# A change to a kernel

A Trainium2 kernel in raw Bass. Each change is traced through the code before it is run; then its result is given, and at the end why.

## The inputs

The reference program's inputs, by name, type and shape:

~~~text
x: float32 [1250, 512]
src: int32 [41250]
dst: int32 [41250]
edge_attr_20: float32 [41250, 20]
edge_attr_3: float32 [41250, 3]
edge_weight: float32 [41250]
L0_gnn_W_in2f_s: float32 [128, 128]
L0_gnn_W_in2f_v: float32 [128, 128]
L0_gnn_Wf1: float32 [20, 128]
L0_gnn_bf1: float32 [128]
L0_gnn_Wf2: float32 [128, 768]
L0_gnn_bf2: float32 [768]
L0_gnn_W1_s: float32 [256, 128]
L0_gnn_W1_v: float32 [256, 128]
L0_gnn_W2_s: float32 [128, 128]
L0_gnn_W2_v: float32 [128, 128]
L0_ffn_Wg: float32 [512, 8]
L0_ffn_W1: float32 [8, 512, 1024]
L0_ffn_b1: float32 [8, 1024]
L0_ffn_W2: float32 [8, 1024, 512]
L0_ffn_b2: float32 [8, 512]
~~~

## The kernel

This version passes the check below. Parts that the changes do not touch are left out, as marked.

~~~python
import math
from contextlib import ExitStack
import numpy as np
import concourse.bass as bass
from concourse import mybir
from concourse.alu_op_type import AluOpType as ALU
F32 = mybir.dt.float32
I32 = mybir.dt.int32
BF16 = mybir.dt.bfloat16
F16 = mybir.dt.float16
ACT = mybir.ActivationFunctionType
AX = mybir.AxisListType
P = 128
NODES, HID, FDIM, EDGES, RBF = 1250, 512, 128, 41250, 20
BLOCKS = 10
BP = NODES // BLOCKS
BUCKETS = 20
WIDE = 64
NCOLS = -(-EDGES // P)
PADDED = NCOLS * P
# ... lines 21 to 28 stand in the diff
def by_scalar(n):
    return n % 9 % 2 == 1
def by_pool(n):
    return n >= 8 * BESIDE and n % 9 in (4, 8)
OFFERED = [n for n in range(NCOLS) if by_pool(n)]
TURNS = [n for n in range(NCOLS) if by_scalar(n)]
POSITIVE = len(TURNS)
LEAST = 46
FRACTION = 7
SIGN = 256
# ... lines 39 to 44 stand in the diff
GRING = 6
# ... lines 46 to 52 stand in the diff
MAGIC = 12582912.0
INVALID = 64.0
EPS = 1e-5
LOG2 = math.log(2.0)
Y0 = 1.0 / math.sqrt(4.0 * math.pi)
Y1 = math.sqrt(3.0 / (4.0 * math.pi))
EXPERTS, FFN = 8, 1024
CAP = max(NODES * 2 // EXPERTS, 1)
RCH = 3
ROWS = (128, 120, 64)
ROW_AT = (0, 128, 248)
HTAIL = ROWS[2]
HALVES = 2
RANKS = CAP + HTAIL
HK, FK = HID // P, FFN // P
SEARCH, UNROLL = 15, 5
TOK = 6
W_A, W_Q, W_D, W_B = range(4)
P_A, P_D, P_Q, P_B, PRODS = 0, 1, 4, 5, 8
SUM_A, SUM_D0, SUM_C0, SUM_B = 0, 1, 4, 7
SUMS = 8 * BP
class Chain:
    def __init__(self, eng, sem, n=0):
        self.eng, self.sem, self.n = eng, sem, n
    def add(self, ins):
        self.n += 1
        ins.then_inc(self.sem, 1)
    def wait(self):
        self.eng.wait_ge(self.sem, self.n)
    def __call__(self, ins):
        self.add(ins)
        self.wait()
def hold(eng, semaphore, value, passed):
    eng.wait_ge(semaphore, value)
    eng.sem_inc(passed, 1)
def build(nc, x, src, rec_in, w_s, w_v, wf1, bf1, wf2, bf2, w1s, w1v, w2s, w2v,
          wg, wu, bu, wd, bd, out):
    ctx = ExitStack()
    with ctx:
        def sb(name, shape, dtype=F32):
            return ctx.enter_context(nc.sbuf_tensor(name, shape, dtype))
        def sem(name):
            return ctx.enter_context(nc.semaphore(name))
        table_d = nc.dram_tensor("table_d", [NODES, HID], F32, kind="Internal").ap()
# ... lines 97 to 105 left out
        sums = region_s[:, 0:BUCKETS * HID]
        sums_t = region_u[:, 0:BLOCKS * SUMS]
        x1 = region_x[0:BP, :].rearrange("p (t h) -> p t h", t=BLOCKS)
        def by_bucket(flat):
            return flat.rearrange("p (b j) -> p b j", b=BUCKETS)
        masks = region_x[:, 0:BUCKETS * NCOLS // 2].bitcast(BF16)
        at_planes = BUCKETS * NCOLS // 2
        planes = region_x[:, at_planes:at_planes + PLANES * NCOLS].rearrange("p (k j) -> p k j", k=PLANES)
        target, local, bucket, bad = (planes[:, k, :] for k in range(PLANES))
        scan = region_r[:, 0:BUCKETS * NCOLS]
        at_slots = OH_RING * TILES // 2
# ... lines 117 to 120 left out
        gath = sb("gath", [P, GRING, HID])
        prod = sb("prod", [P, PRING, PRODS, FDIM])
        squares = prod[:, 2:4, :, :].rearrange("p a b c -> p (a b c)")[:, 0:4 * NCOLS].rearrange("p (k j) -> p k j", k=4)
        oneh = sb("oneh", [P, PRING, 4, WIDE])
        recs = sb("recs", [P, RING, QUAD, REC])
        rec_t = sb("rec_t", [P, RING, P])
        h_t = sb("h_t", [P, RING, QUAD * P])
        soft = sb("soft", [P, 2, QUAD * P])
# ... lines 129 to 134 left out
        parts = [h_flat[:, k * TILES:(k + 1) * TILES] for k in range(2)]
        cnt, before, total, off, ends, tiles, upto, base, row_at = (
            h_flat[:, k * BUCKETS:(k + 1) * BUCKETS] for k in range(9))
        at_map = 9 * BUCKETS
        bucket_le = h_flat[:, at_map:at_map + TCOLS * BUCKETS].rearrange("p (k b) -> p k b", k=TCOLS)
# ... lines 140 to 143 left out
        iota_i = sb("iota_i", [P, TILES], I32)
# ... lines 145 to 150 left out
        wf1_sb = sb("wf1_sb", [P, QUAD, FDIM])
# ... lines 152 to 174 left out
        inv_i = sb("inv_i", [P, TILES], I32)
# ... lines 176 to 184 left out
        ps_c = PS[:, 5, 0:2 * BUCKETS]
        ps_inv = PS[:, 1, 0:TILES]
# ... lines 187 to 196 left out
        pool_passed = sem("pool_passed")
# ... lines 198 to 234 left out
        recs_in = [sem(f"recs_in{r}") for r in range(RING)]
        rows_in = [sem(f"rows_in{g}") for g in range(GRING)]
        rec_t_ready = sem("rec_t_ready")
# ... lines 238 to 245 left out
        prod_ready = sem("prod_ready")
# ... lines 247 to 291 left out
        prod_f = prod[:, :, :, :].rearrange("p a b c -> p (a b c)")
# ... lines 293 to 336 left out
        with nc.Block() as block:
            @block.sync
            def _(sp):
# ... lines 340 to 342 left out
                for to, of in ((w_in[:, 0, :], w_s), (w_in[:, 1, :], w_v),
                               *((wf1_sb[k * REC:k * REC + RBF, k, :], wf1) for k in range(QUAD)),
                               (wf2_raw, wf2[:, 0:4 * FDIM]),
                               (bf2_raw, bf2.rearrange("(a n) -> a n", a=1)[:, 0:4 * FDIM].to_broadcast(
# ... lines 347 to 365 left out
                sp.dma_start(by_bucket(sums), c_rep[:, :].unsqueeze(1).to_broadcast([P, BUCKETS, HID])).then_inc(s_zero, 16)
                sp.dma_start(bu_raw[:, :], bu.rearrange("e (k f) -> (e k) f", f=P)).then_inc(s_bu, 16)
                for t in range(0, BLOCKS, 2):
                    sp.wait_ge(prod_ready, 8 * QUAD + 2 * QUAD * t)
                    sp.dma_start(x1[:, t:t + 2, :], x.rearrange("(p t) h -> p t h", t=BLOCKS)[:, t:t + 2, :]
                                 ).then_inc(s_x1, 16)
                for part in range(2 * PARTS):
                    sp.wait_ge(prod_ready, (32 + 3 * part) * QUAD)
                    (load_up, load_down)[part // PARTS](sp, 1, 1, part % PARTS)
            @block.gpsimd
            def _(pool):
                link = Chain(pool, s_pool)
                nc.gpsimd.iota(iota_i[:, :], pattern=[[1, TILES]], base=0, channel_multiplier=0).then_inc(s_const, 1)
# ... lines 379 to 399 left out
                def directions():
# ... lines 401 to 408 left out
                    link(nc.gpsimd.tensor_tensor(vec, vec, out_.unsqueeze(2).to_broadcast([P, NCOLS, 3]), ALU.mult))
# ... lines 410 to 412 left out
                def weights():
                    pool.wait_ge(s_small, 16 * (11 + QUAD))
# ... lines 415 to 417 left out
                    def by_parts(out_, raw):
                        for to, at, f in ((W_A, 0, Y0), (W_Q, half, Y1), (W_B, 1, Y1 / math.sqrt(3.0)),
                                          (W_D, half + 1, Y0)):
                            link(nc.gpsimd.tensor_scalar(out_[:, to, :], raw[:, at:at + half - 1:2], f, None, ALU.mult))
                    by_parts(wf2_sb, wf2_raw)
                    by_parts(crow, bf2_raw)
                    link(nc.gpsimd.tensor_scalar(b1col[:, 1:2], b1col[:, 0:1], -1.0, None, ALU.mult))
                    link(nc.gpsimd.tensor_scalar(b1col[:, 2:3], b1col[:, 0:1], LOG2, None, ALU.subtract))
                    link(nc.gpsimd.tensor_scalar(b1rep[:, :], ones[:, 0:96], b1col[:, 2:3], None, ALU.mult))
                    link(nc.gpsimd.tensor_scalar(w2s_x[:, EXPERTS:], w2_sb[:, 0, :], 1.0 / math.sqrt(FDIM), None, ALU.mult))
                    link(nc.gpsimd.tensor_scalar(w2v_g[:, 0:FDIM], w2_sb[:, 1, :],
                                                 1.0 / math.sqrt(FDIM * 2 * FDIM), None, ALU.mult))
                    link(nc.gpsimd.memset(c_sb[:, :], 0.0))
                    link(nc.gpsimd.memset(ones_c[:, :], 1.0))
                    pool.sem_inc(s_cps, 1)
                def split_constants():
                    pool.wait_ge(s_cps, 3)
                    link(nc.gpsimd.tensor_tensor(crow, crow, c_raw.rearrange("p (k f) -> p k f", k=4), ALU.add))
                    for n in range(3):
                        link(nc.gpsimd.tensor_copy(cpart, crow))
                        link(nc.gpsimd.tensor_copy(c_sb[32 * n:32 * n + 1, :],
                                                   cpart[32 * n:32 * n + 1].rearrange("p k f -> p (k f)")))
                        link(nc.gpsimd.tensor_tensor(crow, crow, cpart, ALU.subtract))
                    pool.sem_inc(s_wready, 1)
                weights()
                lengths()
                directions()
                split_constants()
                def offered_one_hots():
                    pool.wait_ge(i_name, 1)
                    for n in OFFERED:
                        j = column(n)
                        pool.wait_ge(i_done, n - OH_RING + 1)
                        nc.gpsimd.tensor_scalar(slot_oh[:, n % OH_RING, :], iota_h[:, 0:P], bucket[:, j:j + 1],
                                                name[:, j:j + 1], ALU.is_equal, ALU.mult).then_inc(i_hot, 1)
                offered_one_hots()
                pool.wait_ge(s_table, 16 * (BLOCKS // 2))
                def gather_record(t):
                    q, k = t // QUAD, t % QUAD
                    if q >= RING:
                        hold(pool, prod_ready, t - RING * QUAD + 1, pool_passed)
                        pool.wait_ge(ohy_ready, t - RING * QUAD + 1)
                    nc.gpsimd.indirect_dma_start(
                        out=recs[:, q % RING, k, :], out_offset=None, in_=rec_d,
                        in_offset=bass.IndirectOffsetOnAxis(ap=inv_i[:, t:t + 1], axis=0)).then_inc(recs_in[q % RING], 16)
# ... lines 463 to 469 stand in the diff
                        out=gath[:, t % GRING, :], out_offset=None, in_=table_d,
                        in_offset=bass.IndirectOffsetOnAxis(
                            ap=recs[:, q % RING, k, R_DST:R_DST + 1].bitcast(I32), axis=0)).then_inc(rows_in[t % GRING], 16)
                pool.wait_ge(s_recd, 32)
                hold(pool, i_ready, 1, pool_passed)
# ... lines 475 to 482 stand in the diff
            def _(act):
                def evacuate_x(t):
                    act.wait_ge(s_xt, t + 1)
                    nc.scalar.copy(prod[:, t % 2, 0:4, 0:BP],
                                   PS[:, 2 + t % 2, 0:4 * BP].rearrange("p (k n) -> p k n", k=4)).then_inc(s_xte, 1)
                def evacuate_table(t):
                    act.wait_ge(s_tab, t + 1)
                    nc.scalar.copy(tab_sb[0:BP, t, :], PS[0:BP, 6 + t % 2, :]).then_inc(s_tabe, 1)
                def distance(m):
                    j = column(TURNS[m])
                    if m == 0:
                        act.wait_ge(i_name, 1)
                    if m >= FAR:
                        act.wait_ge(i_slot, m - FAR + 1)
                    nc.scalar.activation(far[:, m % FAR, :], iota_h[:, 0:P], ACT.Abs, bias=bucket[:, j:j + 1],
                                         scale=-1.0).then_inc(i_far, 1)
                def slot_one_hot(m):
                    n = TURNS[m]
                    j = column(n)
                    act.wait_ge(i_far, m + 1)
                    if n >= OH_RING:
                        act.wait_ge(i_done, n - OH_RING + 1)
                    nc.scalar.activation(slot_oh[:, n % OH_RING, :], far[:, m % FAR, :], ACT.Relu, bias=name[:, j:j + 1],
                                         scale=minus_name[:, j:j + 1]).then_inc(i_slot, 1)
                def slot_columns(first, last):
                    turns = range(scalars_until(first), scalars_until(last))
                    for m in turns:
                        distance(m)
                        if m > turns[0]:
                            slot_one_hot(m - 1)
                    slot_one_hot(turns[-1])
                act.wait_ge(s_x, 16)
                for t in range(BLOCKS):
                    nc.scalar.activation(tab_sb[0:BP, t, :], x_sb[0:BP, t, :], ACT.Copy, scale=-1.0 / HID,
                                         accum_out=x_stat[0:BP, 0, t:t + 1]).then_inc(s_mean, 1)
                for t in range(BLOCKS):
                    act.wait_ge(s_mean, t + 1)
                    nc.scalar.activation(tab_sb[0:BP, t, :], x_sb[0:BP, t, :], ACT.Square, bias=x_stat[0:BP, 0, t:t + 1],
                                         accum_out=x_stat[0:BP, 1, t:t + 1]).then_inc(s_mean, 1)
                act.wait_ge(s_var, 1)
                nc.scalar.activation(rstd[0:BP, 1, :], rstd[0:BP, 0, :], ACT.Sqrt).then_inc(s_rt, 1)
                act.wait_ge(s_norm, 1)
                for t in range(BLOCKS):
# ... lines 526 to 534 left out
                        nc.scalar.activation(squares[:, 0, :], squares[:, 3, :], ACT.Sqrt).then_inc(s_rt, 1)
                    slot_columns(BESIDE * t, BESIDE * t + BESIDE // 2)
                    evacuate_table(t)
                    if t + 2 < BLOCKS:
                        evacuate_x(t + 2)
                    slot_columns(BESIDE * t + BESIDE // 2, BESIDE * (t + 1))
                slot_columns(BESIDE * BLOCKS, NCOLS)
                nc.scalar.preload_act_table_set("natural_log_exp_and_others")
                act.wait_ge(s_wready, 2)
                act.wait_ge(s_cps, 4)
                act.wait_ge(s_zero, 16)
                nc.scalar.copy(c_rep[:, :], ps_d).then_inc(s_cps, 1)
                act.wait_ge(i_done, NCOLS)
                act.wait_ge(s_fold, 1)
                nc.scalar.copy(w_t.rearrange("p k f -> p (k f)"), ps_fold).then_inc(s_folded, 1)
                act.wait_ge(s_fold, 2)
                nc.scalar.copy(fold[:, FDIM:FDIM + 5 * EXPERTS], ps_fold[:, 0:5 * EXPERTS]).then_inc(s_folded, 1)
                act.wait_ge(s_fold, 3)
                for n in range(2):
                    at = n * (FDIM + 3 * EXPERTS)
                    nc.scalar.copy(w12[:, n, :, EXPERTS:],
                                   ps_fold[:, at:at + FDIM].unsqueeze(1).to_broadcast([P, 3, FDIM]))
                    nc.scalar.copy(w12[:, n, :, 0:EXPERTS],
                                   ps_fold[:, at + FDIM:at + FDIM + 3 * EXPERTS].rearrange("p (i e) -> p i e", i=3)
                                   ).then_inc(s_folded, 1)
                act.wait_ge(s_folded, 4)
                def size_of_z(q):
                    act.wait_ge(m1_done, q + 1)
                    nc.scalar.activation(soft[:, 0, :], ps_h, ACT.Abs, bias=b1col[:, 0:1]).then_inc(soft_chain, 1)
                def exp_of_z(q):
                    act.wait_ge(soft_chain, 2 * q + 1)
                    nc.scalar.activation(soft[:, 0, :], soft[:, 0, :], ACT.Exp, scale=-1.0).then_inc(soft_chain, 1)
                def log_of_z(q, first=False):
                    act.wait_ge(soft_chain, 2 * q + 2)
                    if not first:
                        act.wait_ge(h_ready, q)
                    nc.scalar.activation(soft[:, 1, :], soft[:, 0, :], ACT.Ln, bias=1.0).then_inc(ln_ready, 1)
                def scaled_one_hots(t, r, k, slot):
                    act.wait_ge(oh_ready, t + 1)
                    for i in range(3):
                        last = nc.scalar.activation(oneh[:, slot, 1 + i, :], oneh[:, slot, 0, :], ACT.Copy,
                                                    scale=recs[:, r, k, R_VEC + i:R_VEC + i + 1])
                    last.then_inc(ohy_ready, 1)
# ... lines 578 to 598 stand in the diff
                for r in range(RING):
                    step(r, r, first=r == 0)
                with act.Fori(1, BODIES) as i:
                    for r in range(RING):
                        step(i * RING + r, r)
                for q in range(BODIES * RING, QUADS):
                    step(q, q % RING, left=QUADS - 1 - q)
            @block.vector
            def _(dve):
                link = Chain(dve, s_v)
                def newton_rsqrt(out_, v, root, tmp):
                    link(nc.vector.reciprocal(out_, root))
                    link(nc.vector.tensor_tensor(tmp, out_, out_, ALU.mult))
                    link(nc.vector.tensor_tensor(tmp, tmp, v, ALU.mult))
                    link(nc.vector.tensor_scalar(tmp, tmp, -0.5, 1.5, ALU.mult, ALU.add))
                    link(nc.vector.tensor_tensor(out_, out_, tmp, ALU.mult))
                def rounded(out_, in_, scale, shift):
                    link(nc.vector.tensor_scalar(out_, in_, scale, shift, ALU.mult, ALU.add))
                    link(nc.vector.tensor_scalar(out_, out_, MAGIC, None, ALU.add))
                    link(nc.vector.tensor_scalar(out_, out_, MAGIC, None, ALU.subtract))
                tail = slice(NCOLS - TAIL, NCOLS)
                def count_edges():
                    link(nc.vector.tensor_copy(target, src_i))
                    rounded(local, target, 1.0 / BUCKETS, -0.475)
                    link(nc.vector.scalar_tensor_tensor(out=bucket, in0=local, scalar=-float(BUCKETS), in1=target,
                                                        op0=ALU.mult, op1=ALU.add))
                    link(nc.vector.tensor_scalar(bad[:, tail], target[:, tail], NODES - 0.5, INVALID, ALU.is_ge, ALU.mult))
                    link(nc.vector.tensor_tensor(bucket[:, tail], bucket[:, tail], bad[:, tail], ALU.add))
                    for b in range(BUCKETS):
                        link.add(nc.vector.tensor_scalar(by_bucket(masks)[:, b, :], bucket, float(b), None, ALU.is_equal))
                    link.wait()
                    link(nc.vector.tensor_tensor_scan(scan, masks, masks, 0.0, ALU.add, ALU.bypass))
                    link(nc.vector.tensor_copy(ends, by_bucket(scan)[:, :, NCOLS - 1]))
                    link.add(nc.vector.tensor_copy(cnt[:, 0:1], ends[:, 0:1]))
                    link.add(nc.vector.tensor_tensor(cnt[:, 1:], ends[:, 1:], ends[:, :-1], ALU.subtract))
                    link.wait()
                    dve.sem_inc(s_tot, 1)
                def place_buckets():
                    dve.wait_ge(s_base, 1)
                    link(nc.vector.tensor_copy(h_flat[:, BUCKETS:3 * BUCKETS], ps_c))
                    rounded(tiles, total, 1.0 / P, 0.498)
                    link(nc.vector.tensor_tensor_scan(upto, tiles, tiles, 0.0, ALU.add, ALU.bypass))
                    link(nc.vector.tensor_tensor(base, upto, tiles, ALU.subtract))
# ... lines 642 to 645 left out
                def pick_places():
                    at = by_bucket(scan)
                    for b in range(BUCKETS):
# ... lines 649 to 670 left out
                def map_tiles():
                    link(nc.vector.tensor_copy(tile_f[:, 0], tile_i[:, :]))
                    link(nc.vector.tensor_tensor(bucket_le, tile_f[:, 0].unsqueeze(2).to_broadcast([P, TCOLS, BUCKETS]),
                                                 upto.unsqueeze(1).to_broadcast([P, TCOLS, BUCKETS]), ALU.is_ge))
                    link(nc.vector.tensor_reduce(tile_f[:, 1], bucket_le, AX.X, ALU.add))
                    link(nc.vector.tensor_scalar(tile_f[:, 1], tile_f[:, 1], BUCKETS - 1.0, float(HID), ALU.min, ALU.mult))
                    dve.sem_inc(s_map, 1)
                def node_logits():
                    def over_experts(column):
                        return column.unsqueeze(2).to_broadcast([BP, BLOCKS, EXPERTS])
                    link(nc.vector.tensor_tensor(base_lg[:, :, :], ps_lg, over_experts(rstd[0:BP, 1, :]), ALU.mult))
                    dve.wait_ge(s_folded, 2)
                    link(nc.vector.tensor_tensor(mean_lg[:, :, :], cs[0:BP].unsqueeze(1).to_broadcast([BP, BLOCKS, EXPERTS]),
                                                 over_experts(x_stat[0:BP, 0, :]), ALU.mult))
                    link(nc.vector.tensor_tensor(base_lg[:, :, :], base_lg[:, :, :], mean_lg[:, :, :], ALU.subtract))
                def column_one_hots(n):
# ... lines 687 to 689 left out
                    last = nc.vector.tensor_scalar(tile_oh[:, slot, :], iota_h[:, 0:TILES], target[:, j:j + 1], None,
                                                   ALU.is_equal)
                    if not by_scalar(n) and not by_pool(n):
                        last = nc.vector.tensor_scalar(slot_oh[:, slot, :], iota_h[:, 0:P], bucket[:, j:j + 1],
                                                       name[:, j:j + 1], ALU.is_equal, ALU.mult)
                    last.then_inc(i_oh, 1)
                def read_names():
                    part, at = parts[0].bitcast(I32), parts[1].bitcast(I32)
                    bits = ps_inv.bitcast(I32)
                    link(nc.vector.tensor_scalar(part, bits, 23 - FRACTION, (1 << FRACTION) - 1, ALU.logical_shift_right,
                                                 ALU.bitwise_and))
                    link(nc.vector.tensor_scalar(at, bits, 23, None, ALU.logical_shift_right))
                    link(nc.vector.scalar_tensor_tensor(out=parts[0], in0=part, scalar=float(NCOLS), in1=at,
                                                        op0=ALU.mult, op1=ALU.add))
                    link(nc.vector.tensor_scalar(parts[1], at, float(SIGN), float(POSITIVE - SIGN), ALU.is_ge, ALU.mult))
                    link(nc.vector.tensor_tensor(parts[0], parts[0], parts[1], ALU.add))
                    link(nc.vector.tensor_scalar(inv_i[:, :], parts[0], 1.0 - LEAST, 0.0, ALU.add, ALU.max))
                link(nc.vector.memset(wf1_sb[:, :, :], 0.0))
                dve.sem_inc(s_wready, 1)
                dve.wait_ge(s_src, 16)
                count_edges()
                dve.sem_inc(s_local, 1)
                dve.wait_ge(s_const, 8)
                link(nc.vector.tensor_copy(iota_f[:, :], iota_i[:, 0:WIDE]))
                link(nc.vector.tensor_scalar(name_i, name_i, 23 - FRACTION, None, ALU.logical_shift_left))
                link(nc.vector.tensor_copy(iota_h[:, 0:TILES], iota_i[:, :]))
                node_variance()
                place_buckets()
                node_scales()
                pick_places()
                split_places()
                map_tiles()
                for j in range(NCOLS):
                    column_one_hots(j)
                    if j == 3 * BESIDE:
                        dve.wait_ge(s_rt, 2)
                        nc.vector.reciprocal(squares[:, 1, :], squares[:, 0, :]).then_inc(s_recip, 1)
                dve.wait_ge(s_mapped, 1)
                link(nc.vector.tensor_copy(map_i[:, :], PS[0:1, 4, 0:TCOLS * P]))
                dve.wait_ge(i_done, NCOLS)
                read_names()
                dve.sem_inc(i_ready, 1)
                dve.wait_ge(s_zero, 16)
                node_logits()
                def hidden(q, r):
# ... lines 735 to 746 stand in the diff
                                            rec[:, R_W:R_W + 1], ALU.is_equal, ALU.mult).then_inc(oh_ready, 1)
                def products(t, r, k, slot, body):
                    g, turn = (QUAD * r + k) % GRING, (QUAD * r + k) // GRING
                    s, v = gath[:, g, 0:FDIM], gath[:, g, FDIM:].rearrange("p (i f) -> p i f", i=3)
                    w = ps_w[slot].rearrange("p (k f) -> p k f", k=4)
                    dve.wait_ge(rows_in[g], body * 32 + 16 * turn + 16)
# ... lines 753 to 763 stand in the diff
                    if not first:
                        dve.wait_ge(flushed, t)
                    block = sums[:, bass.ds(at, HID)]
# ... lines 767 to 791 stand in the diff
                transpose_records(0, 0)
                hidden(0, 0)
                transpose_records(1, 0)
                for r in range(RING):
                    step(r, r, 0, first=r == 0)
                with dve.Fori(1, BODIES) as i:
                    for r in range(RING):
# ... lines 799 to 805 stand in the diff
                pe.wait_ge(s_tot, 1)
                nc.tensor.matmul(ps_c[:, 0:BUCKETS], lower[:, :], cnt, start=True, stop=True)
                nc.tensor.matmul(ps_c[:, BUCKETS:2 * BUCKETS], ones[:, :], cnt, start=False, stop=True,
                                 skip_group_check=True).then_inc(s_base, 1)
                for b in range(BUCKETS):
                    pe.wait_ge(s_pick, b + 1)
                    last = nc.tensor.matmul(ps_place, ident[:, :], by_bucket(scan)[:, b, :], start=b == 0,
                                            stop=b == BUCKETS - 1)
                last.then_inc(s_place, 1)
                def transpose_x(t):
                    pe.wait_ge(s_xn, t + 1)
                    if t >= 2:
                        pe.wait_ge(s_xte, t - 1)
                    for k in range(4):
                        cols = x_sb[0:BP, t, 0:FDIM] if k == 0 else x_sb[0:BP, t, FDIM + k - 1:HID:3]
                        last = nc.tensor.transpose(PS[:, 2 + t % 2, k * BP:(k + 1) * BP], cols, ident[0:BP, 0:BP])
                    last.then_inc(s_xt, 1)
                def table_block(t):
                    pe.wait_ge(s_xte, t + 1)
                    pe.wait_ge(i_name, 1)
                    for k in range(4):
                        nc.tensor.matmul(ps_lg[:, t, :], prod[:, t % 2, k, 0:BP], wg_sb[:, k, :], start=k == 0, stop=k == 3,
                                         skip_group_check=True)
                    if t >= 2:
                        pe.wait_ge(s_tabe, t - 1)
                    for k in range(4):
                        last = nc.tensor.matmul(PS[0:BP, 6 + t % 2, k * FDIM:(k + 1) * FDIM],
                                                prod[:, t % 2, k, 0:BP], w_in[:, min(k, 1), :],
                                                start=k == 0, stop=k == 3, skip_group_check=True)
                    last.then_inc(s_tab, 1)
                def add_column(n):
                    slot = n % OH_RING
                    pe.wait_ge(i_oh, n + 1)
                    if by_scalar(n):
                        pe.wait_ge(i_slot, scalars_until(n) + 1)
                    if by_pool(n):
                        pe.wait_ge(i_hot, OFFERED.index(n) + 1)
                    nc.tensor.matmul(ps_inv, slot_oh[:, slot, :], tile_oh[:, slot, :], start=n == 0, stop=n == NCOLS - 1
                                     ).then_inc(i_done, 1)
                transpose_x(0)
                transpose_x(1)
                pe.wait_ge(s_cps, 1)
                nc.tensor.matmul(ps_d[0:96, :], b1rep[:, :], wf2_sb[:, :, :].rearrange("p k f -> p (k f)"),
                                 start=True, stop=True).then_inc(s_cps, 1)
# ... lines 850 to 875 left out
                                     start=True, stop=True)
                    for k in range(4):
                        nc.tensor.matmul(ps_fold[:, 3 * EXPERTS:4 * EXPERTS], ones[:, :], wg_sb[:, k, :], start=False,
                                         stop=k == 3, skip_group_check=True)
                    nc.tensor.matmul(ps_fold[:, 4 * EXPERTS:5 * EXPERTS], w_t[:, 2, :], wg_sb[:, 0, :], start=False,
                                     stop=True, skip_group_check=True).then_inc(s_fold, 1)
                    pe.wait_ge(s_folded, 2)
                    for n in range(2):
                        at = n * (FDIM + 3 * EXPERTS)
                        last = nc.tensor.matmul(ps_fold[:, at:at + FDIM + 3 * EXPERTS], w_t[:, n, :], w2v_g,
                                                start=n == 0, stop=True, skip_group_check=True)
                    last.then_inc(s_fold, 1)
                fold_weights()
                def first_layer(q, r):
                    pe.wait_ge(rec_t_ready, q + 1)
                    for k in range(QUAD):
                        to = ps_h.rearrange("p (k g e) -> p k g e", k=QUAD, g=QUAD)[:, :, k, :]
                        last = nc.tensor.matmul(to, wf1_sb[:, k, :], rec_t[:, r, :],
                                                start=k == 0, stop=k == QUAD - 1, skip_group_check=True)
                    last.then_inc(m1_done, 1)
                def second_layer(q, r, k, slot):
                    pe.wait_ge(h_ready, q + 1)
                    pe.wait_ge(seeded, QUAD * q + k + 1)
                    nc.tensor.matmul(ps_w[slot], h_t[:, r, k * P:(k + 1) * P],
                                     wf2_sb[:, :, :].rearrange("p k f -> p (k f)"),
                                     start=False, stop=True, skip_group_check=True).then_inc(w_ready, 1)
                def sum_tile(t, slot, bank, first=False):
                    pe.wait_ge(prod_ready, t + 1)
                    pe.wait_ge(ohy_ready, t + 1)
                    if not first:
                        pe.wait_ge(flushed, t - SRING + 1)
                    def plain(half):
                        return nc.tensor.matmul(
                            PS[0:WIDE, bank, half * 2 * FDIM:(half + 1) * 2 * FDIM], oneh[:, slot, 0, :],
                            prod[:, slot, 2 * half:2 * half + 2, :].rearrange("p k f -> p (k f)"),
                            start=half == 0, stop=half == 1, skip_group_check=True)
                    def scaled(i):
                        to = PS[WIDE:P, bank, :].rearrange("p (k f) -> p k f", k=4)[:, i:4:3 - i, :]
                        return nc.tensor.matmul(to, oneh[:, slot, 1 + i, :],
                                                prod[:, slot, P_Q:P_B + i + 1:1 + i, :],
                                                start=i == 0, stop=i == 2, skip_group_check=True)
                    scaled(0)
                    plain(0)
# ... lines 919 to 930 stand in the diff
                for r in range(RING):
                    step(r, r, 0)
                with pe.Fori(1, BODIES) as i:
                    for r in range(RING):
                        step(i * RING + r, r, i)
                for q in range(BODIES * RING, QUADS):
                    step(q, q % RING, q // RING, left=QUADS - 1 - q)
        def take_sums(copy, b, bank):
            n = -(-(NODES - b) // BUCKETS)
            at = b % BLOCKS * SUMS
            to = sums_t[:, at:at + SUMS].rearrange("p (g k n) -> p g k n", g=2, k=4)[:, :, :, b // BLOCKS:b // BLOCKS + 2 * n - 1:2]
            return copy(to, PS[:, bank, :].rearrange("p (k g n) -> p g k n", k=4, g=2)[:, :, :, 0:n])
        with nc.Block() as block:
            @block.sync
            def _(sp):
                for part in range(2 * PARTS):
                    sp.wait_ge(n_c, -(-(part + 1) * FFN // SUMS))
                    (load_up, load_down)[part // PARTS](sp, 0, 0, part % PARTS)
                sp.wait_ge(n_x1, BLOCKS)
                sp.dma_start(out.rearrange("(p t) h -> p t h", t=BLOCKS), x1).then_inc(s_out0, 16)
                sp.wait_ge(n_xn, BLOCKS)
                sp.dma_start(xn_d.rearrange("(p t) h -> p t h", t=BLOCKS), xn).then_inc(s_xnd, 16)
            @block.gpsimd
            def _(pool):
                nc.gpsimd.iota(tok_i[:, 0, :], pattern=[[0, BLOCKS]], base=0, channel_multiplier=1).then_inc(g_tok, 1)
                nc.gpsimd.iota(tok_i[:, 1, :], pattern=[[1, BLOCKS]], base=0, channel_multiplier=0).then_inc(g_tok, 1)
                link = Chain(pool, g_tok, 2)
                link(nc.gpsimd.memset(tok[:, :, :, :], 0.0))
                for k in range(2):
                    link(nc.gpsimd.tensor_copy(tok[:, :, :, k], tok_i[:, k, :].unsqueeze(1).to_broadcast(
                        [BP, EXPERTS, BLOCKS])))
                pool.wait_ge(g_pr, 2)
                link(nc.gpsimd.tensor_copy(rest[:, :, :], probs[:, :, :].rearrange("p t e -> p e t")))
                for k in range(2, 5):
                    link(nc.gpsimd.tensor_copy(tok[:, :, :, k], rest[:, :, :]))
                    if k < 4:
                        link(nc.gpsimd.tensor_tensor(rest[:, :, :], rest[:, :, :], tok[:, :, :, k], ALU.subtract))
                pool.sem_inc(g_list, 1)
            @block.scalar
            def _(act):
                def scalar_part(t):
                    z = PS[:, 2 + t % 2, 0:BP]
                    act.wait_ge(n_b, t + 1)
# ... lines 974 to 1005 left out
            def _(dve):
                link = Chain(dve, s_v2)
                def over_experts(column):
                    return column.unsqueeze(2).to_broadcast([BP, BLOCKS, EXPERTS])
# ... lines 1010 to 1032 left out
                link(nc.vector.tensor_copy(rsel[:, :].rearrange("k (t e) -> k t e", e=EXPERTS),
                                           ident[0:EXPERTS, 0:EXPERTS].unsqueeze(1).to_broadcast(
# ... lines 1035 to 1045 left out
                link(nc.vector.tensor_tensor(mean_lg[:, :, :], cs[0:BP].unsqueeze(1).to_broadcast([BP, BLOCKS, EXPERTS]),
# ... lines 1047 to 1067 left out
                link(nc.vector.tensor_tensor(probs[:, :, :], probs[:, :, :], red[:, 1, :].unsqueeze(2).to_broadcast(
# ... lines 1069 to 1076 left out
                def search_step(i):
                    nc.vector.tensor_tensor(cand[:, 0, :], thr[:, :].to_broadcast([GE, 4]), adds,
# ... lines 1079 to 1184 left out
        with nc.Block() as block:
            @block.sync
            def _(sp):
                def biases(e, slot):
                    sp.dma_start(bd_sb[:, slot, :], bd[bass.ds(e, 1), :].to_broadcast([P, HID])).then_inc(w_bd[slot], 16)
                    for n in range(HALVES):
                        sp.dma_start(bd_half[n * HTAIL:(n + 1) * HTAIL, slot, :],
                                     bd[bass.ds(e, 1), n * HID // 2:(n + 1) * HID // 2].to_broadcast([HTAIL, HID // 2])
# ... lines 1193 to 1207 left out
            def _(pool):
# ... lines 1209 to 1211 left out
                def gather(e, slot):
                    pool.wait_ge(f_tx, 4 * e + 4)
                    hold(pool, l_idx, e + 1, pool_passed)
# ... lines 1215 to 1219 left out
                def add_rows(e, slot):
                    for c in range(RCH):
                        hold(pool, f_y, RCH * e + c + 1 + 6, pool_passed)
# ... lines 1223 to 1266 left out
            def _(dve):
# ... lines 1268 to 1295 left out
                def biased(e, slot, body):
                    dve.wait_ge(w_bd[slot], 16 * (1 + HALVES) * body + 16 * (1 + HALVES))
# ... lines 1298 to 1321 left out
            def _(pe):
# ... lines 1323 to 1325 left out
                def transpose_rows(e, slot, body, k):
                    if k == 0:
                        for c in range(RCH):
                            pe.wait_ge(f_rows[slot][c], 16 * body + 16)
# ... lines 1330 to 1344 left out
                def layer_one(e, slot, body, ahead):
                    pe.wait_ge(w_up[slot], 16 * PARTS * body + 16 * PARTS)
# ... lines 1347 to 1355 left out
                def layer_two(e, slot, body):
                    pe.wait_ge(w_dn[slot], 16 * PARTS * body + 16 * PARTS)
# ... lines 1358 to 1372 left out
                def expert(e, slot, body, ahead, listed=True):
                    layer_one(e, slot, body, ahead)
                    if listed:
                        list_of(e + 2)
                    layer_two(e, slot, body)
# ... lines 1378 to 1386 left out
def kernel(x, src, dst, edge_attr_20, edge_attr_3, edge_weight, L0_gnn_W_in2f_s, L0_gnn_W_in2f_v,
# ... lines 1388 to 1392 left out
    rec_in[:EDGES, 0:RBF] = np.asarray(edge_attr_20)
    rec_in[:EDGES, R_W] = np.asarray(edge_weight)
    rec_in[:EDGES, R_VEC:R_VEC + 3] = np.asarray(edge_attr_3)
    rec_in[EDGES:, R_VEC:R_VEC + 3] = 1.0
    rec_in[:EDGES, R_DST] = np.asarray(dst).astype(np.int32).view(np.float32)
    rec_in = rec_in.reshape(NCOLS, P, REC).transpose(1, 0, 2)
    targets = np.full(PADDED, 4000, np.int32)
    targets[:EDGES] = np.asarray(src)
# ... lines 1401 to 1414 left out
~~~

## The check

Each version is built for the chip and then run in the instruction-level simulator with its race detector on. The run must end, and the outputs must be finite and agree with the reference within bounds. A version can fail by a data race, a semaphore race, a deadlock, NaN or inf, wrong values, a read of memory that it has not written, or a refusal by the build. The simulator fills memory that was never written with NaN and refuses most reads of bytes that still belong to an earlier tile.

## Change 1, to the kernel above

~~~diff
--- before.py
+++ after.py
@@ -21,8 +21,10 @@
 TAIL = -(-(PADDED - EDGES) // P)
 PLANES = 4
 QUAD = 4
-TILES = -(-((EDGES + BUCKETS * (P - 1)) // P) // QUAD) * QUAD
+USED = (EDGES + BUCKETS * (P - 1)) // P
+TILES = -(-USED // QUAD) * QUAD
 QUADS = TILES // QUAD
+LAST = USED - QUAD * (QUADS - 1)
 TCOLS = -(-TILES // P)
 OH_RING = 32
 BESIDE = 12
@@ -39,6 +41,8 @@
 FAR = 4
 def scalars_until(n):
     return sum(by_scalar(c) for c in range(n))
+def tiles_of(left):
+    return QUAD if left >= 1 else LAST
 def column(n):
     return scalars_until(n) if by_scalar(n) else POSITIVE + n - scalars_until(n)
 RING = 3
@@ -46,7 +50,7 @@
 PRING = 4
 SRING = 3
 SUM_BANKS = (0, 1, 7)
-BODIES = QUADS // RING
+BODIES = (QUADS - RING) // RING
 REC = 32
 PARTS = 4
 R_W, R_VEC, R_LOCAL, R_DST = 20, 21, 24, 25
@@ -463,7 +467,7 @@
                 def gather_source(t):
                     q, k = t // QUAD, t % QUAD
                     if k == 0:
-                        hold(pool, recs_in[q % RING], 16 * QUAD * (q // RING + 1), pool_passed)
+                        hold(pool, recs_in[q % RING], 16 * QUAD * (q // RING) + 16 * tiles_of(QUADS - 1 - q), pool_passed)
                     if t >= GRING:
                         hold(pool, s_done, 2 * (t - GRING + 1), pool_passed)
                     nc.gpsimd.indirect_dma_start(
@@ -475,8 +479,8 @@
                 pool.wait_ge(s_wready, 2)
                 for t in range(GRING):
                     gather_record(t)
-                for t in range(TILES):
-                    if t + GRING < TILES:
+                for t in range(USED):
+                    if t + GRING < USED:
                         gather_record(t + GRING)
                     gather_source(t)
             @block.scalar
@@ -578,21 +582,23 @@
                 def seed(t, slot):
                     act.wait_ge(prod_ready, t - PRING + 1)
                     nc.scalar.copy(ps_w[slot], c_rep[:, :]).then_inc(seeded, 1)
-                def step(q, r, left=2, first=False):
+                def step(q, r, left=RING, first=False):
                     nxt, t = (r + 1) % RING, QUAD * q + QUAD
-                    if not first:
+                    n = tiles_of(left)
+                    if not first and n == QUAD:
                         seed(t - 1, 3)
-                    for k in range(3):
+                    for k in range(min(n, 3)):
                         scaled_one_hots(t - QUAD + k, r, k, k)
                     if left >= 1:
                         seed(t, 0)
-                    scaled_one_hots(t - 1, r, 3, 3)
+                    if n == QUAD:
+                        scaled_one_hots(t - 1, r, 3, 3)
                     if left >= 1:
                         size_of_z(q + 1)
                         exp_of_z(q + 1)
                         log_of_z(q + 1)
-                        seed(t + 1, 1)
-                        seed(t + 2, 2)
+                        for k in range(1, min(tiles_of(left - 1), 3)):
+                            seed(t + k, k)
                 size_of_z(0)
                 exp_of_z(0)
                 log_of_z(0, first=True)
@@ -735,12 +741,12 @@
                     dve.wait_ge(ln_ready, q + 1)
                     nc.vector.scalar_tensor_tensor(out=h_t[:, r, :], in0=ps_h, scalar=b1col[:, 1:2],
                                                    in1=soft[:, 1, :], op0=ALU.max, op1=ALU.add).then_inc(h_ready, 1)
-                def transpose_records(r, body):
-                    dve.wait_ge(recs_in[r], 16 * QUAD * body + 16 * QUAD)
+                def transpose_records(r, body, n=QUAD):
+                    dve.wait_ge(recs_in[r], 16 * QUAD * body + 16 * n)
                     nc.vector.transpose(rec_t[:, r, :], recs[:, r].rearrange("p k c -> p (k c)")).then_inc(rec_t_ready, 1)
-                def one_hot(t, r, k, slot, body, first=False):
+                def one_hot(t, r, k, slot, body, first=False, n=QUAD):
                     rec = recs[:, r, k, :]
-                    dve.wait_ge(recs_in[r], 16 * QUAD * body + 16 * QUAD)
+                    dve.wait_ge(recs_in[r], 16 * QUAD * body + 16 * n)
                     if not first:
                         dve.wait_ge(s_done, 2 * t - 2 * PRING + 2)
                     nc.vector.tensor_scalar(oneh[:, slot, 0, :], iota_f[:, :], rec[:, R_LOCAL:R_LOCAL + 1],
@@ -753,11 +759,10 @@
                     dve.wait_ge(w_ready, t + 1)
                     nc.vector.tensor_tensor(prod[:, slot, P_A:P_Q + 1:P_Q - P_A, :], w[:, W_A:W_Q + 1, :],
                                             s.unsqueeze(1).to_broadcast([P, 2, FDIM]), ALU.mult)
-                    nc.vector.tensor_tensor(prod[:, slot, P_D:P_D + 3, :],
-                                            w[:, W_D:W_D + 1, :].to_broadcast([P, 3, FDIM]), v, ALU.mult)
-                    nc.vector.tensor_tensor(prod[:, slot, P_B:P_B + 3, :],
-                                            w[:, W_B:W_B + 1, :].to_broadcast([P, 3, FDIM]), v, ALU.mult
-                                            ).then_inc(prod_ready, 1)
+                    nc.vector.tensor_tensor(
+                        prod[:, slot, :, :].rearrange("p (g k) f -> p g k f", g=2)[:, :, 1:4, :],
+                        w[:, W_D:W_B + 1, :].unsqueeze(2).to_broadcast([P, 2, 3, FDIM]),
+                        v.unsqueeze(1).to_broadcast([P, 2, 3, FDIM]), ALU.mult).then_inc(prod_ready, 1)
                 def flush(t, bank, first=False):
                     at = dve.value_load(map_i[0:1, bass.ds(t, 1)], min_val=0, max_val=(BUCKETS - 1) * HID)
                     dve.wait_ge(s_done, 2 * t + 2)
@@ -767,25 +772,29 @@
                     nc.vector.tensor_tensor(block, block, PS[:, bank, :], ALU.add).then_inc(flushed, 1)
                 def flush_of(q, r, k, first=False):
                     flush(QUAD * q + k, SUM_BANKS[(QUAD * r + k) % SRING], first=first)
-                def step(q, r, body, left=2, first=False):
+                def step(q, r, body, left=RING, first=False):
                     nxt, nbody, t = (r + 1) % RING, body + (r + 1) // RING, QUAD * q
+                    here, then = tiles_of(left), tiles_of(left - 1)
                     products(t, r, 0, 0, body)
                     if not first:
                         flush_of(q - 1, (r - 1) % RING, 3)
-                    one_hot(t + 3, r, 3, 3, body, first=first)
-                    for k in range(1, QUAD):
+                    if here == QUAD:
+                        one_hot(t + 3, r, 3, 3, body, first=first)
+                    for k in range(1, here):
                         products(t + k, r, k, k, body)
                     flush_of(q, r, 0, first=first)
                     if left >= 1:
-                        one_hot(t + QUAD, nxt, 0, 0, nbody)
+                        one_hot(t + QUAD, nxt, 0, 0, nbody, n=then)
                         hidden(q + 1, nxt)
+                    if here < QUAD:
+                        return
                     flush_of(q, r, 1)
                     if left >= 1:
-                        one_hot(t + QUAD + 1, nxt, 1, 1, nbody)
+                        one_hot(t + QUAD + 1, nxt, 1, 1, nbody, n=then)
                     if left >= 2:
-                        transpose_records((r + 2) % RING, body + (r + 2) // RING)
+                        transpose_records((r + 2) % RING, body + (r + 2) // RING, n=tiles_of(left - 2))
                     flush_of(q, r, 2)
-                    if left >= 1:
+                    if left >= 1 and then == QUAD:
                         one_hot(t + QUAD + 2, nxt, 2, 2, nbody)
                 for k in range(3):
                     one_hot(k, 0, k, k, 0, first=True)
@@ -799,7 +808,7 @@
                         step(i * RING + r, r, i)
                 for q in range(BODIES * RING, QUADS):
                     step(q, q % RING, q // RING, left=QUADS - 1 - q)
-                flush_of(QUADS - 1, (QUADS - 1) % RING, 3)
+                flush_of(QUADS - 1, (QUADS - 1) % RING, LAST - 1)
             @block.tensor
             def _(pe):
                 pe.wait_ge(s_const, 8)
@@ -919,12 +928,13 @@
                     scaled(1)
                     plain(1).then_inc(s_done, 1)
                     scaled(2).then_inc(s_done, 1)
-                def step(q, r, body, left=2):
-                    for k in range(QUAD):
+                def step(q, r, body, left=RING):
+                    here = tiles_of(left)
+                    for k in range(here):
                         second_layer(q, r, k, k)
                         if k == 2 and left >= 1:
                             first_layer(q + 1, (r + 1) % RING)
-                    for k in range(QUAD):
+                    for k in range(here):
                         sum_tile(QUAD * q + k, k, SUM_BANKS[(QUAD * r + k) % SRING],
                                  first=isinstance(q, int) and q == 0 and k < SRING)
                 first_layer(0, 0)
~~~

### Trace

1. Hunks, in order.
- Constants: USED, TILES, LAST are split; TILES keeps its formula.
- `tiles_of(left)` is new.
- BODIES changes.
- GpSimd: `gather_source`'s hold on `recs_in`; record and row loops end at USED.
- ScalarE `step`: seeds and scaled one-hots of a short last quad (`seeded`, `ohy_ready`, `ps_w`).
- VectorE: `transpose_records` and `one_hot` take n (`recs_in`).
- VectorE `products`: two multiplies become one over `prod` planes 1-3 and 5-7.
- VectorE `step`: short quad, early return; the last flush uses LAST-1.
- TensorE `step`: `here` tiles instead of QUAD.

2. Constants. 41250 + 20*127 = 43790, and 43790 // 128 = 342 = USED. TILES = 344, QUADS = 86, LAST = 342 - 340 = 2. Can an edge lie in tile 342 or 343? The sum of ceil(cnt/128) over 20 buckets is at most floor((41250 + 20*127)/128) = 342, so every occupied tile is below 342. Dropping the last two drops no edge.

3. BODIES = 83 // 3 = 27. The loop `Fori(1, BODIES)` with three steps covers q = 3 to 80; the unrolled tail covers q = 81 to 85 with left = 4, 3, 2, 1, 0. The first three steps and the loop use left = 3, for which `tiles_of(left)`, `tiles_of(left - 1)` and `tiles_of(left - 2)` are all 4. The largest looped q, 80, has five quads behind it, so those answers are right. Step 83 has left 2, and `tiles_of(0)` = 2 correctly describes quad 85. With the old count of 28 that step would sit in the loop; the new count takes it out.

4. Record gathers. `gather_record` is issued for t = 0 to 5, then t + 6 while below 342, the last being 341 at loop t = 335. Quad 85 uses slot 85 % 3 = 1. Quads 1, 4, ..., 82 are 28 quads and leave `recs_in[1]` at 28*64 = 1792; tiles 340 and 341 bring 1824. `gather_source(340)` holds for 64*28 + 32 = 1824, which is reached. For quad 84, slot 0 and 28 earlier quads, it holds for 1792 + 64 = 1856, which four gathers give. The VectorE waits for quad 85 use body 28: in step 83, r = 2, body 27, (r + 2) // 3 = 1 gives 28 and n = 2; in step 84, r = 0 and nxt = 1 keep 28. Both are 1824.

5. Does `transpose_records` of quad 85 read something unwritten? It reads all of `recs[:, 1]`, of which k = 2, 3 now keep records of tiles 330 and 331. Those bytes were written by earlier gathers counted in the 1792, and no later DMA writes them. Thus the operand is finite old data, already ordered. The resulting columns of `h_t` for k = 2, 3 are computed but no `second_layer` uses them. The old records' index bits meet the zeros of `wf1_sb`, as with the other records' index bits.

6. ScalarE. In step 84, left = 1, n = 4, t = 340: seed(339,3), scaled one-hots 336 to 338, seed(340,0), scaled one-hot 339, the three softplus instructions of quad 85, then `range(1, min(2, 3))` gives seed(341,1). In step 85 n = 2: scaled one-hots 340 and 341 only, and seed(343,3) is skipped. The order of seeds stays by tile, so `seeded` reaches 342, which is TensorE's last wait, 4*85 + 1 + 1. A middle step, q = 40, gives the old sequence: seeds 163, 164, 165, 166.

7. VectorE steps. Step 84: products 336, flush 335, one_hot 339, products 337 to 339, flush 336, one_hot 340, hidden(85), flush 337, one_hot 341, no transpose, flush 338, no one_hot 342. Step 85: products 340, flush 339, no one_hot 343, products 341, flush 340, return. The final call flushes 4*85 + 1 = 341. Flush numbers run without a gap, and each `flushed` wait at t has exactly t earlier flushes. `oh_ready` ends at 342, matching ScalarE's wait t + 1 = 342. The bank for tile 341 is `SUM_BANKS[(4*1 + 1) % 3]` = bank 7 in both `flush_of` and TensorE's `sum_tile`.

8. TensorE. Step 84 issues `second_layer` for four tiles and `first_layer(85)` at k == 2; its `rec_t_ready` wait of 86 is met by the two opening transposes plus steps 0 to 83. Step 85 issues two second layers and two sums. `sum_tile(341)` waits `flushed` >= 339, meaning tile 338 is out of bank 7; VectorE does flush 338 at the end of step 84. `s_done` ends at 684, the final flush's 2*341 + 2. Is there a cycle? `products` 341 needs `w_ready` 342, which needs seed 341, which needs `prod_ready` >= 338, reached in step 84. Row gather 341 needs `s_done` >= 2*336 = 672, from tile 335. No wait looks forward.

9. `rows_in` for t = 340: g = 4, turn 0, body 28, wait 28*32 + 16 = 912. Tiles with t % 6 = 4 up to 340 number 57, and 57*16 = 912. For 341, g = 5 and the same count holds. The `sp` waits on `prod_ready` reach at most (32 + 21)*4 = 212, below 342.

10. The merged multiply. `prod[:, slot]` as (g k) with k 1:4 is planes 1, 2, 3 and 5, 6, 7, that is P_D..P_D+2 and P_B..P_B+2. `w[:, W_D:W_B + 1]` is planes 2 and 3; broadcast over i, g = 0 takes W_D and g = 1 takes W_B, with v repeated over g. The values equal the removed pair's. Is a three-free-dimension operand legal? The Trainium skill's page on DVE scalar operands names the tensor_tensor layout as three 3-D patterns, and its SBUF page counts partitions apart in `num_active_channels`; the shape [P, 2, 3, 128] fits exactly. The PSUM page allows VectorE one tensor input in PSUM: `w` is that one, v is in SBUF.

11. Signalling of `products`: the removed instruction had no increment; the merged one carries `prod_ready`, still one per tile and issued last after the plane 0 and 4 multiply. Readers and the next seed still wait on it. Planes 0/4 and the rest are disjoint.

12. Weighing. No wait exceeds what is produced, no skipped tile holds edges, and the product planes match. The riskiest new access is the full-slot transpose of quad 85 over two old records; it closes on the 1792 already counted in `recs_in[1]` and on no consumer of those columns. The residual doubt is the builder's handling of the four-dimension operands and waits in unprinted lines. The forecast is a pass.

Verdict before the run: it passes the check (chance of passing: 88 in 100).

### Result

The version passed the check. It also gave the right result on a Trainium2 chip.

## Why change 1 passed

A near version failed with a data race:

~~~text
RaceCondition: Single-core race (core 0)
READ(recs) without proper synchronization with prior op WRITE(recs) that updates recs_in2 to 48, but this READ only waited on recs_in2 >= 32. The prior op is SDMA packets on SWDGE queue 0 (qPoolDynamic) engines 0,1,2,3,4,5,6,7,8,9,10,11,12,13,14,15 (#14 on engine 0).
Prior Instruction I-366 :  PL DMACopy out=[dt.float32@recs_set+320:[[384, 128], [1, 32]]] in=[dt.float32@rec_d_set:[[32, 41345], [1, 32]], dt.int32@inv_i_set+10:[[344, 128], [1, 1]], R[Pool_last_index_364]] queue=qPoolDynamic mode=Copy oob_is_err=True cce_op=AluOpType.bypass single_packet=False ant_dge_precooked=False  update:S[recs_in2]+=16
[cut]
~~~

From that version to this one:

~~~diff
--- before.py
+++ after.py
@@ -51,5 +51,5 @@
 SRING = 3
 SUM_BANKS = (0, 1, 7)
-BODIES = QUADS // RING
+BODIES = (QUADS - RING) // RING
 REC = 32
 PARTS = 4
@@ -583,5 +583,5 @@
                     act.wait_ge(prod_ready, t - PRING + 1)
                     nc.scalar.copy(ps_w[slot], c_rep[:, :]).then_inc(seeded, 1)
-                def step(q, r, left=2, first=False):
+                def step(q, r, left=RING, first=False):
                     nxt, t = (r + 1) % RING, QUAD * q + QUAD
                     n = tiles_of(left)
@@ -773,5 +773,5 @@
                 def flush_of(q, r, k, first=False):
                     flush(QUAD * q + k, SUM_BANKS[(QUAD * r + k) % SRING], first=first)
-                def step(q, r, body, left=2, first=False):
+                def step(q, r, body, left=RING, first=False):
                     nxt, nbody, t = (r + 1) % RING, body + (r + 1) // RING, QUAD * q
                     here, then = tiles_of(left), tiles_of(left - 1)
@@ -929,5 +929,5 @@
                     plain(1).then_inc(s_done, 1)
                     scaled(2).then_inc(s_done, 1)
-                def step(q, r, body, left=2):
+                def step(q, r, body, left=RING):
                     here = tiles_of(left)
                     for k in range(here):
~~~

The place most easily broken is `transpose_records((r + 2) % RING, ..., n=tiles_of(left - 2))`: its wait is `16 * QUAD * body + 16 * n`, so a wrong `left` shortens it. Here `left=RING` gives `tiles_of(1)` = 4, a wait of 64 per pass. `BODIES = (QUADS - RING) // RING` = 27 keeps the loop at q = 3 to 80, and q = 83 runs unrolled with left = 2, n = 2, waiting for 1824 on `recs_in[1]`, exactly what is issued.

The near version had `left=2`, so `tiles_of(0)` = 2. In step 0, r = 0, slot 2, the wait is 32, the message's `recs_in2 >= 32`. The unordered write, I-366, goes to `recs` + 320 (slot 2, k = 2) from `inv_i` + 10, tile 10, and raises the semaphore to 48. The reader is not named; it is likely this transpose.

Both lines are needed: with 28 bodies, q = 83 would sit in the loop, and `left=RING` there would wait for 1856, which 1824 never meets (not run). ScalarE's and TensorE's defaults are harmless, since `tiles_of` is 4 for 2 and 1 as for 3 and 2. The rule, that a wait must cover every DMA it reads, comes from the message; the DMA page likewise says only the full increment means landed.

The trace in hindsight. The forecast was right. Step 3 decided it: it checked `tiles_of(left - 2)` for left = 3 and put q = 83 in the unrolled tail with `tiles_of(0)` = 2. Step 4 fixed the matching 1824. Step 11 is inexact: of the two removed multiplies only the `P_D` one had no increment, while the `P_B` one carried `prod_ready`; its count of one per tile stands. Step 6's claim that `seeded` reaches 342 rests on the seeding of tiles 0 to 3, which no printed line shows. The result settles that, and the builder's acceptance of the merged multiply's [P, 2, 3, 128] operands, which step 12 left as doubts.

To carry over. When a pipelined loop gains a short last trip, evaluate each lookahead such as `left - 2` with the default the loop body uses, and check that the loop ends before the first trip whose lookahead meets the short one.
